# A change to a kernel

A Trainium2 kernel in raw Bass. Each change is traced through the code before it is run; then its result is given, and at the end why.

## The kernel

This version passes the check below. Parts that the changes do not touch are left out, as marked.

~~~python
import concourse.bass as bass
from concourse import mybir
from contextlib import ExitStack
FFN_ROWS = 256
def ffn_tiles(tokens, experts):
    return (2 * tokens + experts * (FFN_ROWS - 1)) // FFN_ROWS
def decoder_layer(nc, x, ctx_in, w_in, w_out, ln_g, ln_b, ln1_g, ln1_b, ln2_g, ln2_b,
                  w_q, w_kv, w_o, expert_w, w_g, b_g, rot_cos, rot_sin, batch_of, eye,
                  before, expert_ids, region_base, row_ids, tile_ids, x_rows, y_rows, out):
    F32 = mybir.dt.float32
    BF16 = mybir.dt.bfloat16
    I32 = mybir.dt.int32
# ... lines 13 to 16 left out
    B, S, D = x.shape
    P = 128
    BT = P // S
    NT = B // BT
    assert NT <= 256
    HD = 64
    H = w_q.shape[1] // HD
    HH = H // 2
    UP = HH // BT
    UNITS = 4
    ROT = D // 2
    HI_BITS = -(1 << 12)
    F32R = mybir.dt.float32r
    EPS_LN, EPS_L2 = 1e-5, 1e-6
    N = B * S
    E = w_g.shape[1]
    FC = (expert_w.shape[2] - D) // (2 * D + 1)
    F = FC * P
    W2_AT, B1_AT, B2_AT, W_ROW = F, F + FC * D, F + FC * (D + 1), F + FC * (D + 1) + D
    T = FFN_ROWS
    TB = T // P
    CAP = N + T
    NF = ffn_tiles(N, E)
    ROW = D + 2
    RING, W_RING, X_SLOTS = 4, 7, 8
    ZT = 4
    NZ = NT // ZT
    HALF = NT // 2
    AHEAD_TILES = 16
    assert 2 * HALF * P >= AHEAD_TILES * T + E * (T - 1)
    HALF_TILES = ffn_tiles(HALF * P, E)
    HALF_GROUPS = HALF // ZT
    BESIDE = HALF_GROUPS - 1
    MOST = 3 * NT // 4
    MOST_TILES = ffn_tiles(MOST * P, E)
    MOST_GROUPS = MOST // ZT
    KEPT = [HALF, MOST]
# ... lines 54 to 59 stand in the diff
    out_z = out.rearrange("(t b) s d -> t (b s) d", b=BT)
    ctx = ExitStack()
    with ctx:
        def sb(name, shape, dt=F32):
            return ctx.enter_context(nc.sbuf_tensor(name, shape, dt))
        def pb(name):
            return ctx.enter_context(nc.psum_tensor(name, [P, 512], F32))
        def sem(name):
            return ctx.enter_context(nc.semaphore(name))
        ident = sb("ident", [P, P])
        cosb = sb("cosb", [P, ROT])
        sinb = sb("sinb", [P, ROT])
        member = sb("member", [P, BT])
        m_half = sb("m_half", [P, ZT])
        gcol = sb("gcol", [P, 1])
        bcol = sb("bcol", [P, 1])
        g_ctx = sb("g_ctx", [P, 1])
        b_ctx = sb("b_ctx", [P, 1])
        g_lat = sb("g_lat", [P, 1])
        b_lat = sb("b_lat", [P, 1])
        winT_hi = sb("winT_hi", [P, 3 * D], F32R)
        winT_lo = sb("winT_lo", [P, 3 * D], F32R)
        woutT = sb("woutT", [P, D])
        score_hi = sb("score_hi", [P, H, D], F32R)
        score_lo = sb("score_lo", [P, H, D], F32R)
        value_w = sb("value_w", [P, H, D])
        win_raw = sb("win_raw", [P, 3, D])
        wout_raw = sb("wout_raw", [P, D])
        wq_raw = sb("wq_raw", [P, H * HD])
        wkv_raw = sb("wkv_raw", [P, 2 * H * HD])
        wo_raw = sb("wo_raw", [P, H // 2, D])
        wqT = sb("wqT", [P, H // 2, D])
        wkT = sb("wkT", [P, H // 2, D])
        wvT = sb("wvT", [P, H // 2, D])
        X_RING = 4
        x_raw = sb("x_raw", [P, X_RING, D])
        c_raw = sb("c_raw", [P, X_RING, D])
# ... lines 97 to 197 left out
        f_y = wvT[:].rearrange("p (q b) d -> p q b d", q=RING)
        e_y = t_flat.rearrange("p (q s c d) -> p q s c d", q=RING, s=2, c=ZT)
        e_z = [probs[:, 0], probs[:, 1], probs_n[:, 0], probs_n[:, 1]]
        e_out = value_w[:].rearrange("p (q c) d -> p q c d", c=ZT)
        e_st = sb("e_st", [P, RING, ZT, 6])
        e_mv = sb("e_mv", [P, RING, ZT, 2])
        e_ve = sb("e_ve", [P, RING, ZT])
        e_rs = sb("e_rs", [P, RING, ZT])
        e_nm = sb("e_nm", [P, RING, ZT])
        eps_ln = sb("eps_ln", [P, ZT])
        eps_l2 = sb("eps_l2", [P, ZT])
        eps_out = sb("eps_out", [P, ZT])
# ... lines 210 to 229 left out
            return chain_bank(j)[:, 256:384]
        B_XT = ps_b[:, 0:P]
        B_RANK = ps_b[:, 128:128 + E]
        B_GATE = ps_b[:, 144:144 + E]
        B_COUNT = ps_b[:, 160:160 + E]
        KV_BACK = ps_b[:, 256:512]
        F_XT = ps_u[:, 0:T]
        e_zp = [bank[:].rearrange("p (c d) -> p c d", c=ZT) for bank in (ps_s[0], ps_s[1], ps_pT, ps_a)]
        F_H = [ps_s, [ps_pT, ps_a]]
        F_Y = [ps_t[:, 0:TB * D], ps_o[:, 0:TB * D]]
        def KVT(j):
            return (ps_pT if 2 <= j < 4 else ps_u)[:, 0:BT * P]
        def U_BANK(n):
            return ps_t if n < 8 and n % 2 else ps_u
        s_norm = sem("s_norm")
        s_rot = sem("s_rot")
        s_lat = sem("s_lat")
        s_gate = sem("s_gate")
        s_place = sem("s_place")
        s_ident = sem("s_ident")
        s_win = sem("s_win")
        s_wq = sem("s_wq")
        s_wk = sem("s_wk")
        s_wv = sem("s_wv")
        s_wo = sem("s_wo")
        half_set = sem("half_set")
        win_kept = sem("win_kept")
        prep_ps = sem("prep_ps")
        prep_act = sem("prep_act")
        prep_dve = sem("prep_dve")
        x_in = [sem(f"x_in{q}") for q in range(X_RING)]
        c_in = [sem(f"c_in{q}") for q in range(X_RING)]
        names = """in_stats in_moments in_eps in_rstd x_hat_done c_hat_done xT_ps xnT_done xn_full_done xnT_lo_done qkv_ps qkv_done sq_done
        qk_eps qk_rstd rot_step kvp_done pick_done at_ps yT_done wo_ps
        neg_top_done g_lat_set kv_ps z1_done z1_stats z1_moments z1_eps z1_rstd x1_done l_hat_done
        kv_hi_done kv_lo_done kvT_ps kvT_done lT_done u_ps u_done s_ps max_done exp_done inv_done p_done pT_ps pT_hi_done pT_lo_done
        t_ps t_done o_ps z2_done z2_stats z2_moments z2_eps z2_rstd x2_done
# ... lines 267 to 273 stand in the diff
         kv_hi_done, kv_lo_done, kvT_ps, kvT_done, lT_done, u_ps, u_done, s_ps, max_done, exp_done, inv_done,
         p_done, pT_ps, pT_hi_done, pT_lo_done, t_ps, t_done, o_ps, z2_done, z2_stats, z2_moments, z2_eps, z2_rstd,
         x2_done, x2T_ps, x2T_done, gate_ps, logits_done, gexp_done,
# ... lines 277 to 283 stand in the diff
        pad_filled = [sem(f"pad_filled{q}") for q in range(PAD_RING)]
        dump_filled = sem("dump_filled")
        f_in = [sem(f"f_in{q}") for q in range(X_SLOTS)]
        fw_in = [sem(f"fw_in{q}") for q in range(W_RING)]
        y_routed = [sem(f"y_routed{q}") for q in range(RING)]
        e_in = [sem(f"e_in{q}") for q in range(RING)]
        def count(n):
            return max(n, 0) if isinstance(n, int) else n
        def settle(eng):
            eng.nop(nofuse=True)
        def periods(eng, period):
            for t in range(NT):
                period(t, t % 4)
        def on(t, lag):
            return not isinstance(t, int) or 0 <= t + lag < NT
        def unit_on(t, k):
            return not isinstance(t, int) or 0 <= 4 * t + k < UNITS * NT
        def pair_on(t, p):
            return on(t, 2 - p)
        def one(t):
            return bass.ds(t, 1)
        banks = [ps_s[0], ps_s[1], ps_pT, ps_b, ps_t]
        BANKS = len(banks)
        def turned_jobs(raw, lo, dst):
            return [("t", [raw[:, lo + (4 * g + c) * P:lo + (4 * g + c + 1) * P] for c in range(4)],
                     dst[:, 4 * g:4 * g + 4].rearrange("p c d -> p (c d)")) for g in range(2)]
        def heads_of(g, w):
            return w.rearrange("p (c r) d -> p c r d", r=2)[:, 4 * (g // 2):4 * (g // 2) + 4, g % 2]
        jobs = [("in", [win_raw[:, c] for c in range(3)] + [wout_raw[:]], None)]
        jobs += turned_jobs(wq_raw, 0, wqT) + turned_jobs(wkv_raw, 0, wkT)
        jobs += [("m", g, None) for g in range(4)]
        EARLY = len(jobs)
        jobs += turned_jobs(wkv_raw, H * HD, wvT)
        jobs += [("v", g, heads_of(g, value_w[:])) for g in range(4)]
        ACT_JOBS = [0, 2, 4, 5, 6, 7, 8, 9, 11, 13]
        DVE_JOBS = [1, 3, 5, 6, 7, 8, 10, 12, 14]
        def job_bank(at):
# ... lines 321 to 329 left out
        def _(sp):
            def load(j):
                q = j % X_RING
                sp.wait_ge(z1_done, count(j - (X_RING - 1)))
                sp.wait_ge(c_hat_done, count(j - (X_RING - 1)))
                sp.dma_start(x_raw[:, q:q + 1, :], x_t[one(j), :, :].rearrange("t p d -> p t d")).then_inc(x_in[q], 16)
                sp.dma_start(c_raw[:, q:q + 1, :], ctx_t[one(j), :, :].rearrange("t p d -> p t d")).then_inc(c_in[q], 16)
            sp.dma_start(ident[:], eye).then_inc(s_ident, 16)
            load(0)
            load(1)
            sp.dma_start(wq_raw[:], w_q).then_inc(s_wq, 16)
            sp.dma_start(wkv_raw[:, 0:H * HD], w_kv[:, 0:H * HD]).then_inc(s_wk, 16)
            load(2)
            load(3)
            sp.dma_start(wkv_raw[:, H * HD:2 * H * HD], w_kv[:, H * HD:2 * H * HD]).then_inc(s_wv, 16)
            sp.dma_start(wo_raw[:], w_o.rearrange("(c p) n -> p c n", p=P)).then_inc(s_wo, 16)
            sp.dma_start(tri[:], before).then_inc(s_place, 16)
            sp.dma_start(eids[:], expert_ids).then_inc(s_place, 16)
            sp.dma_start(rbase[:], region_base).then_inc(s_place, 16)
            sp.dma_start(tids[0:NF], tile_ids.rearrange("o i -> i o")).then_inc(s_place, 16)
            sp.wait_ge(pad_ready, 2)
            pad_rows = pad_row[:].rearrange("p (o d) -> p o d", o=1).to_broadcast([P, TB, ROW])
            sp.dma_start(x_rows[E * CAP:E * CAP + T, :].rearrange("(b p) d -> p b d", p=P), pad_rows).then_inc(dump_filled, 16)
# ... lines 353 to 355 left out
            def clear(n):
                q = n % PAD_RING
                sp.wait_ge(pad_filled[q], 16 * (n // PAD_RING))
                sp.dma_start(regions[n * P:(n + 1) * P], pad_row[:].rearrange("p (o d) -> p o d", o=1).to_broadcast([P, E, ROW])
# ... lines 360 to 364 left out
            periods(sp, period)
# ... lines 366 to 369 left out
            def rows_in(i):
                k, q = part_of(i), i % X_SLOTS
                base = sp.value_load(base_i[i:i + 1, k:k + 1], min_val=0, max_val=E * CAP)
                if i >= X_SLOTS:
                    sp.wait_ge(y_routed[(i - X_SLOTS) % RING], 16 * TB * ((i - X_SLOTS) // RING + 1))
                sp.dma_start(f_x[:, q], x_rows[bass.ds(base, T), :].rearrange("(p b) d -> p b d", p=P)).then_inc(f_in[q], 16)
            def weights_in(i):
                k, q = part_of(i), i % W_RING
                e = sp.value_load(exw_i[i:i + 1, k:k + 1], min_val=0, max_val=E - 1)
                if i < 3:
                    sp.wait_ge(s_ps, UNITS * (NT - 2))
                elif i < W_RING:
                    sp.wait_ge(s_ps, UNITS * NT)
                else:
                    sp.wait_ge(f_y_ps, i - (W_RING - 1))
                    sp.wait_ge(f_yb_done, i - (W_RING - 1))
                sp.dma_start(f_w[q].rearrange("p (o f) -> p o f", o=1),
                             expert_w[bass.ds(e, 1), :, :].rearrange("e p f -> p e f")).then_inc(fw_in[q], 16)
            def last_in(g):
                q = g % RING
                if RING <= g < BESIDE + RING:
                    sp.wait_ge(e_sum_done, g - (RING - 1))
                if g >= BESIDE + RING:
                    sp.wait_ge(e_psum_done, g - BESIDE - (RING - 1))
                if g in (0, HALF_GROUPS, MOST_GROUPS):
                    tiles = {0: HALF_TILES, HALF_GROUPS: MOST_TILES, MOST_GROUPS: NF}[g]
                    for n, s in enumerate(y_routed):
                        sp.wait_ge(s, 16 * TB * len(range(n, tiles, RING)))
                sp.dma_start(e_y[:, q].rearrange("p s c d -> p (s c) d"),
                             y_rows[bass.ds(g * (2 * ZT * P), 2 * ZT * P), :].rearrange("(p r) d -> p r d", p=P)
                             ).then_inc(e_in[q], 16)
            sp.wait_ge(tab_ready, 1)
            for i in range(3):
                rows_in(i)
            for i in range(3):
                weights_in(i)
            for i in range(3, NF):
                if i == AHEAD_TILES:
                    sp.wait_ge(tab_ready, 2)
                    for s in x_routed:
                        sp.wait_ge(s, 16 * NT)
                    for q, s in enumerate(pad_filled):
                        sp.wait_ge(s, 16 * len(range(q, CAP // P, PAD_RING)))
                    sp.wait_ge(dump_filled, 16)
                rows_in(i)
                weights_in(i)
                if i in IN_AT:
                    last_in(IN_AT.index(i))
            for g in range(BESIDE):
                if IN_AT[g] >= NF:
                    last_in(g)
            for g in range(BESIDE, NZ):
# ... lines 422 to 428 stand in the diff
        @block.gpsimd
        def _(pool):
            nc.gpsimd.memset(m_half[:], -0.5).then_inc(half_set, 1)
            nc.gpsimd.memset(eps_ln[:], EPS_LN).then_inc(half_set, 1)
            nc.gpsimd.memset(eps_out[:], 4 * EPS_LN).then_inc(half_set, 1)
            nc.gpsimd.memset(eps_l2[:], EPS_L2).then_inc(half_set, 1)
            nc.gpsimd.memset(eps_x1[:, 0:1], EPS_LN / 4).then_inc(half_set, 1)
            nc.gpsimd.memset(eps_x1[:, 1:2], EPS_LN * EPS_LN / (4 * (1 + EPS_LN))).then_inc(half_set, 1)
            nc.gpsimd.iota(rids[:].rearrange("p (g c) s -> p g c s", c=ZT), pattern=[[2 * ZT * P, NZ], [1, ZT], [ZT, 2]],
                           base=0, channel_multiplier=2 * ZT).then_inc(half_set, 1)
            for dst, src in ((g_ctx, ln1_g), (b_ctx, ln1_b), (g_lat, ln2_g), (b_lat, ln2_b)):
                pool.dma_start(dst[:], src.rearrange("(p o) -> p o", o=1)).then_inc(s_lat, 16)
            pool.dma_start(wg_sb[:], w_g).then_inc(s_gate, 16)
            pool.dma_start(bg_sb[:], b_g.rearrange("(o d) -> o d", o=1).to_broadcast([P, E])).then_inc(s_gate, 16)
            def rstd(var, ve, rs, eps, moments, n_moments, eps_done, rstd_done, j):
                pool.wait_ge(moments, n_moments)
                nc.gpsimd.tensor_tensor(ve, var, eps[:, 0:var.shape[-1]], ALU.add).then_inc(eps_done, 1)
                pool.wait_ge(eps_done, j + 1)
                nc.gpsimd.tensor_tensor(rs, ve, m_half[:, 0:rs.shape[-1]], ALU.pow).then_inc(rstd_done, 1)
            def scale(t, k):
                n, sl = t * 4 + k, k % 2
                pool.wait_ge(inv_done, n + 1)
                pool.wait_ge(pT_ps, count(n - 1))
                nc.gpsimd.tensor_tensor(
                    probs_n[:, sl], probs[:, sl],
                    inv_sum[:, sl, :].rearrange("p (u o) -> p u o", o=1).to_broadcast([P, UP, P]),
                    ALU.mult).then_inc(p_done, 1)
            def route(j, q, sl):
                pool.wait_ge(rows_kept, j + 1)
                pool.wait_ge(rids_kept, j + 1)
                pool.wait_ge(weight_done, j + 1)
                pool.wait_ge(pos_done, j + 1)
                pool.wait_ge(pad_filled[j % PAD_RING], 16 * (j // PAD_RING + 1))
                settle(pool)
                pool.indirect_dma_start(
                    out=x_rows, out_offset=bass.IndirectOffsetOnAxis(ap=pos_i[:, q, sl:sl + 1].bitcast(U32), axis=0),
                    in_=routed[:, q, sl], in_offset=None, bounds_check=E * CAP - 1,
                    oob_is_err=False).then_inc(x_routed[q], 16)
            def gate_mask(j):
                q = j % 2
                pool.wait_ge(picked_done, j + 1)
                pool.wait_ge(rank_ps, count(j - 1))
                nc.gpsimd.tensor_tensor(mask[:, q], picked[:, q, 0], picked[:, q, 1], ALU.add).then_inc(mask_done, 1)
            def seen_add(j):
# ... lines 473 to 475 left out
                pool.wait_ge(rank_ps, count(j))
                nc.gpsimd.tensor_tensor(seen[:, 1 - q], seen[:, q], mask[:, q], ALU.add).then_inc(seen_done, 1)
            def routed_rows(j):
                q = j % 2
                pool.wait_ge(x_routed[q], count((j - q) * 16))
# ... lines 481 to 503 left out
            def ctx_hat(j):
                q = j % 2
                pool.wait_ge(in_rstd, j + 1)
                pool.wait_ge(kvT_ps, count(j - 1))
                nc.gpsimd.tensor_scalar(c_hat[:, q], c_raw[:, j % X_RING], mv_in[:, q, 1, 0:1], rs_in[:, q, 1:2],
                                        ALU.subtract, ALU.mult).then_inc(c_hat_done, 1)
            def latent_hat(j):
                q = j % 2
                pool.wait_ge(z1_rstd, j + 1)
                nc.gpsimd.tensor_scalar(l_hat[:, q], z1[:, q], mv_z1[:, q, 0:1], rs_z1[:, q, 1:2],
                                        ALU.subtract, ALU.mult).then_inc(l_hat_done, 1)
# ... lines 515 to 573 left out
            def result_out(i):
                q = i % RING
# ... lines 576 to 581 left out
            def sum_rows(g):
                q = g % RING
                pool.wait_ge(e_in[q], 16 * (g // RING + 1))
                pool.wait_ge(e_out_done, count(ZT * g - ZT * (RING - 1)))
                nc.gpsimd.tensor_tensor(e_z[q], e_y[:, q, 0], e_y[:, q, 1], ALU.add).then_inc(e_sum_done, 1)
            def out_rstds(g):
                q = g % RING
                rstd(e_mv[:, q, :, 1], e_ve[:, q], e_rs[:, q], eps_out, e_moments, ZT * (g + 1), e_eps, e_rstd, g)
# ... lines 590 to 619 left out
            for g in range(BESIDE, NZ):
                out_rstds(g)
        @block.scalar
        def _(act):
# ... lines 624 to 666 left out
            def keep_rows(j):
                act.wait_ge(kv_ps, j + 1)
                act.wait_ge(t_ps, count(4 * (j - 3)))
# ... lines 670 to 676 left out
            def exps(t, k):
                n, sl = t * 4 + k, k % 2
                act.wait_ge(max_done, n + 1)
                act.wait_ge(p_done, count(n - 1))
# ... lines 681 to 684 left out
            def round_pT(t, k):
                m, ss = t * 4 + (k - 1), (k - 1) % 2
                act.wait_ge(pT_ps, m + 1)
                act.wait_ge(t_ps, count(m - 1))
# ... lines 689 to 705 left out
            def upper_weights(i):
                act.wait_ge(fw_in[i % W_RING], 16 * (i // W_RING + 1))
                act.wait_ge(f_h_ps, count((i - 1) * (FC // 2)))
                nc.scalar.activation(f_w1_hi[:, i % 2], f_w[i % W_RING][:, 0:F], ACT.Copy).then_inc(f_w1_hi_done, 1)
            def upper_rows(i):
                act.wait_ge(f_xT_ps, i + 1)
                act.wait_ge(f_h_ps, count((i - 1) * (FC // 2)))
# ... lines 713 to 757 left out
            keep_kvT(1)
            x_turned(2)
            keep_prepared(7)
            keep_qkv(2)
            x_turned(3)
            keep_prepared(8)
            keep_qkv(3)
            keep_u(0)
            keep_rows(0)
            keep_u(1)
            keep_u(2)
            keep_rows(1)
            keep_u(3)
            keep_u(4)
            x_turned(4)
            keep_u(5)
            keep_qkv(4)
            keep_kvT(2)
            keep_u(6)
            keep_u(7)
            keep_kvT(3)
            periods(act, period)
            def gelus(i):
                act.wait_ge(fw_in[i % W_RING], 16 * (i // W_RING + 1))
                for c in range(FC):
                    act.wait_ge(f_h_ps, i * (FC // 2) + (c // 2 + 1))
                    if c == 0:
                        act.wait_ge(f_y_ps, count(i - 1))
                    nc.scalar.activation(f_h[:, i % 2, c], F_H[i % 2][c // 2][:, (c % 2) * T:(c % 2 + 1) * T], ACT.Gelu,
                                         bias=f_w[i % W_RING][:, B1_AT + c:B1_AT + c + 1]).then_inc(f_h_done, 1)
            def norm_out(g):
                q = g % RING
                z = e_z[q] if g < BESIDE else e_zp[q]
                act.wait_ge(e_nm_done, g + 1)
                act.wait_ge(s_out[q], 16 * (g // RING))
                for c in range(ZT):
                    nc.scalar.activation(e_out[:, q, c], z[:, c], ACT.Identity, scale=e_rs[:, q, c:c + 1],
# ... lines 795 to 801 stand in the diff
            round_pT(NT, 0)
            gate_exps(NT - 3)
            keep_t(NT, 1, NT % 2)
            nc.scalar.activation(sq_junk[:, 0, 0:1], eps_ln[:, 0:1], ACT.Gelu)
            for i in range(NF + 7):
                if i + 1 < NF:
                    upper_rows(i + 1)
                    upper_weights(i + 1)
                if i < NF:
                    gelus(i)
                if i == 0:
                    keep_x2T(NT - 2)
                if i == 3:
                    keep_x2T(NT - 1)
                if i == 5:
                    gate_exps(NT - 2)
                    gate_exps(NT - 1)
                if i - 5 in SUM_AT:
                    norm_out(SUM_AT.index(i - 5))
# ... lines 821 to 826 stand in the diff
        @block.vector
        def _(dve):
            nc.vector.memset(pad_row[:, 0:D + 1], 0.0).then_inc(pad_ready, 1)
            nc.vector.memset(pad_row[:, D + 1:D + 2].bitcast(I32), 2 * N).then_inc(pad_ready, 1)
            nc.vector.memset(ones[:], 1.0).then_inc(pad_ready, 1)
            nc.vector.memset(ones_row[:], 1.0).then_inc(pad_ready, 1)
            nc.vector.memset(list_at[:, 0], 0.0).then_inc(pad_ready, 1)
            nc.vector.memset(list_row[:, 1, LISTS:LISTS + 1], float(E * CAP)).then_inc(pad_ready, 1)
            nc.vector.memset(seen[:, 0], 0.0).then_inc(seen_done, 1)
            def keep_prepared(at):
                kind, g, dst = jobs[at]
                bank = job_bank(at)
                if kind == "m":
                    dve.wait_ge(prep_act, ACT_JOBS.index(at) + 1)
                    nc.vector.scalar_tensor_tensor(heads_of(g, score_lo[:]), bank[:].rearrange("p (c d) -> p c d", c=4), QS_SCALE,
                                                   heads_of(g, score_hi[:]).bitcast(F32), ALU.mult, ALU.subtract).then_inc(prep_dve, 1)
                    return
                dve.wait_ge(prep_ps, at + 1)
                if kind == "t":
                    nc.vector.tensor_copy(dst, bank[:]).then_inc(prep_dve, 1)
                else:
                    nc.vector.tensor_copy(dst, bank[:].rearrange("p (c d) -> p c d", c=4)).then_inc(prep_dve, 1)
            def in_sums(j):
                dve.wait_ge(x_in[j % X_RING], 16 * (j // X_RING + 1))
                settle(dve)
                nc.vector.bn_stats(st_in[:, j % 2, 0], x_raw[:, j % X_RING]).then_inc(in_stats, 1)
                dve.wait_ge(c_in[j % X_RING], 16 * (j // X_RING + 1))
                settle(dve)
                nc.vector.bn_stats(st_in[:, j % 2, 1], c_raw[:, j % X_RING]).then_inc(in_stats, 1)
            def in_mean(j, i):
                dve.wait_ge(in_stats, 2 * j + i + 1)
                settle(dve)
                nc.vector.bn_aggr(mv_in[:, j % 2, i], st_in[:, j % 2, i]).then_inc(in_moments, 1)
            def in_hats(j):
                dve.wait_ge(in_rstd, j + 1)
                nc.vector.tensor_scalar(x_hat[:, j % 2], x_raw[:, j % X_RING], mv_in[:, j % 2, 0, 0:1], rs_in[:, j % 2, 0:1],
                                        ALU.subtract, ALU.mult).then_inc(x_hat_done, 1)
            def x_full(j):
                dve.wait_ge(xnT_done, j + 1)
                nc.vector.tensor_scalar(xn_full[:, j % 2], A_XT(j), gcol[:, 0:1], bcol[:, 0:1],
                                        ALU.mult, ALU.add).then_inc(xn_full_done, 1)
            def qk(j):
                return qkv[:, j % 2, 0:2 * D].rearrange("p (w d) -> p w d", w=2)[:, :, 0:ROT]
            def rot_turn(j):
# ... lines 871 to 874 left out
                for i in range(2):
                    nc.vector.tensor_tensor(trn[:, :, :, i], pairs[:, :, :, 1 - i],
                                            sn[:, :, :, i].to_broadcast([P, 2, ROT // 2]), ALU.mult).then_inc(rot_step, 1)
            def rot_cos_part(j):
                dve.wait_ge(rot_step, 4 * j + 2)
                nc.vector.tensor_tensor(qk(j), qk(j), cosb[:].rearrange("p (o d) -> p o d", o=1).to_broadcast([P, 2, ROT]),
                                        ALU.mult).then_inc(rot_step, 1)
            def rot_add(j):
                dve.wait_ge(rot_step, 4 * j + 3)
                nc.vector.tensor_tensor(qk(j), qk(j), turned[:, j % 2], ALU.add).then_inc(rot_step, 1)
            def pick_keys(j):
                dve.wait_ge(qk_rstd, j + 1)
                nc.vector.tensor_scalar(k_pick[:, j % 2], member[:], rs_qk[:, j % 2, 1:2], None, ALU.mult).then_inc(pick_done, 1)
            def kv_product(j):
                dve.wait_ge(rot_step, 4 * j + 4)
                nc.vector.tensor_tensor(kv_prod[:, j % 2], qkv[:, j % 2, D:2 * D], qkv[:, j % 2, 2 * D:3 * D],
                                        ALU.mult).then_inc(kvp_done, 1)
            def scale_queries(j):
                dve.wait_ge(at_ps, j + 1)
                for b in range(BT):
                    nc.vector.tensor_scalar(yT[:, j % 2, b * S:(b + 1) * S], A_QT(j)[:, b * S:(b + 1) * S],
                                            A_AT(j)[:, b:b + 1], None, ALU.mult).then_inc(yT_done, 1)
            def z1_sum(j):
                dve.wait_ge(wo_ps, j + 1)
                dve.wait_ge(qk_rstd, j + 1)
                nc.vector.scalar_tensor_tensor(z1[:, j % 2], A_O(j), rs_qk[:, j % 2, 0:1], x_raw[:, j % X_RING], ALU.mult, ALU.add).then_inc(z1_done, 1)
# ... lines 901 to 908 left out
            def x1_norm(j):
                dve.wait_ge(z1_rstd, j + 1)
                nc.vector.tensor_scalar(rows[:, j % ROWS_RING], z1[:, j % 2], mv_z1[:, j % 2, 0:1], rs_z1[:, j % 2, 0:1],
                                        ALU.subtract, ALU.mult).then_inc(x1_done, 1)
# ... lines 913 to 928 left out
            def keep_counts(n):
                then(nc.vector.tensor_copy(cnt_f[:, n, 0], B_COUNT))
                then(nc.vector.tensor_scalar(cnt_f[:, n, 1], B_COUNT, float(T - 1), None, ALU.add))
# ... lines 932 to 942 left out
            def list_rows(n, lists):
# ... lines 944 to 946 left out
                then(nc.vector.tensor_tensor_scan(list_end[:, n, 0:m], ones_row[:, 0:m], length, 0.0, ALU.mult, ALU.add))
                then(nc.vector.tensor_tensor(list_off[:, n, 0:m], at, list_end[:, n, 0:m], ALU.subtract))
                then(nc.vector.tensor_tensor(list_off[:, n, 0:m], list_off[:, n, 0:m], length, ALU.add))
                then(nc.vector.scalar_tensor_tensor(list_row[:, n, 0:m].rearrange("p (l e) -> p l e", e=E),
                                                    list_off[:, n, 0:m].rearrange("p (l e) -> p l e", e=E), float(T),
                                                    rbase[:].rearrange("p (o e) -> p o e", o=1).to_broadcast([P, lists, E]),
                                                    ALU.mult, ALU.add))
            def tile_rows(n, m):
                then(nc.vector.tensor_tensor(row_step[:, n, 0:m], list_row[:, n, 1:m + 1], list_row[:, n, 0:m], ALU.subtract))
                then(nc.vector.tensor_scalar(past[0:NF, n, 0:m], list_end[0:NF, n, 0:m], tids[0:NF, 0:1], None, ALU.is_le))
                then(nc.vector.tensor_tensor(past_step[0:NF, n, 0:m], past[0:NF, n, 0:m], row_step[0:NF, n, 0:m], ALU.mult))
                then(nc.vector.tensor_reduce(row_sum[0:NF, n:n + 1], past_step[0:NF, n, 0:m], axis=AX.X, op=ALU.add))
                then(nc.vector.tensor_reduce(list_f[0:NF, n:n + 1], past[0:NF, n, 0:m], axis=AX.X, op=ALU.add))
            def tile_table(n):
                then(nc.vector.tensor_scalar(base_f[0:NF, n:n + 1], row_sum[0:NF, n:n + 1], tid_rows[0:NF, 0:1], float(E * CAP),
                                             ALU.add, ALU.min))
# ... lines 963 to 966 left out
            def rest_rows(i):
# ... lines 968 to 970 left out
                dve.wait_ge(f_h_ps, count((i - 1) * (FC // 2)))
                nc.vector.tensor_tensor(f_xT_lo[:, i % 2], F_XT, f_xT_hi[:, i % 2].bitcast(F32), ALU.subtract).then_inc(f_xT_lo_done, 1)
            def rest_weights(i):
                dve.wait_ge(f_w1_hi_done, i + 1)
                dve.wait_ge(f_h_ps, count((i - 1) * (FC // 2)))
                nc.vector.tensor_tensor(f_w1_lo[:, i % 2], f_w[i % W_RING][:, 0:F], f_w1_hi[:, i % 2].bitcast(F32),
                                        ALU.subtract).then_inc(f_w1_lo_done, 1)
            def period(t, c, part=None):
                p = c % 2
                p3, p2, p1 = (p + 3) % 2, p, (p + 1) % 2
                def row_max(k):
                    n, sl = t * 4 + k, k % 2
                    dve.wait_ge(s_ps, n + 1)
                    dve.wait_ge(exp_done, count(n - 1))
# ... lines 985 to 994 left out
                def z2_sum():
                    dve.wait_ge(o_ps, t - 1)
                    dve.wait_ge(x1_done, t - 1)
                    nc.vector.tensor_tensor(z2[:, p], ps_o[:, 0:D], rows[:, (t - 2) % ROWS_RING], ALU.add).then_inc(z2_done, 1)
# ... lines 999 to 1006 left out
                def x2_norm():
                    dve.wait_ge(z2_rstd, t - 1)
                    nc.vector.tensor_scalar(rows[:, (t - 2) % ROWS_RING], z2[:, p], mv_z2[:, p, 0:1], rs_z2[:, p, 0:1],
                                            ALU.subtract, ALU.mult).then_inc(x2_done, 1)
                def gate_logits():
                    dve.wait_ge(gate_ps, t - 2)
                    nc.vector.tensor_tensor(logits[:, p3], B_GATE, bg_sb[:], ALU.add).then_inc(logits_done, 1)
# ... lines 1014 to 1017 left out
                def gate_shift():
                    dve.wait_ge(top_done, t - 2)
                    nc.vector.tensor_scalar(neg_top[:, p3], top[:, p3, 0:1], -1.0, None, ALU.mult).then_inc(neg_top_done, 1)
# ... lines 1021 to 1030 left out
                def gate_picked():
                    dve.wait_ge(atf_done, t - 2)
                    dve.wait_ge(mask_done, count(t - 4))
# ... lines 1034 to 1036 left out
                def route_rows():
                    dve.wait_ge(x_routed[p], (t - (p + 4)) * 16)
                    dve.wait_ge(den_i_done, t - 3)
                    nc.vector.tensor_scalar(routed[:, p, :, D], gexp[:, p], den_i[:, p, 0:1], 2.0,
                                            ALU.mult, ALU.mult).then_inc(weight_done, 1)
                def place_all():
# ... lines 1043 to 1045 left out
                    nc.vector.tensor_tensor(pos_all[:, p], B_RANK, rbase[:], ALU.add).then_inc(pos_all_done, 1)
                def place_picked():
                    dve.wait_ge(pos_all_done, t - 3)
                    nc.vector.tensor_tensor(pos_sel[:, p], picked[:, p], pos_all[:, p:p + 1].to_broadcast([P, 2, E]),
                                            ALU.mult).then_inc(pos_sel_done, 1)
                def place_sum():
                    dve.wait_ge(pos_sel_done, t - 3)
                    nc.vector.tensor_reduce(pos_f[:, p], pos_sel[:, p], axis=AX.X, op=ALU.add).then_inc(pos_f_done, 1)
# ... lines 1054 to 1192 left out
            def stats(j):
                dve.wait_ge(c_hat_done, count(j - 1))
# ... lines 1195 to 1218 left out
            nc.vector.tensor_scalar(g_lat[:], g_lat[:], (1 + EPS_LN) ** -0.5, None, ALU.mult).then_inc(g_lat_set, 1)
# ... lines 1220 to 1261 left out
            nc.vector.tensor_scalar(tid_rows[0:NF], tids[0:NF], float(T), None, ALU.mult).then_inc(pad_ready, 1)
            rotate(4)
            x1_norm(3)
            pick(4)
            split_latents(2)
            scale_queries(4)
            periods(dve, period)
            def result(i):
                q = i % RING
                dve.wait_ge(f_y_ps, i + 1)
                dve.wait_ge(f_y_done, count(TB * i - TB))
                nc.vector.tensor_tensor(f_yb[:, i % 2], F_Y[i % 2].rearrange("p (b d) -> p b d", d=D),
                                        f_w[i % W_RING][:, B2_AT:B2_AT + D].rearrange("p (o d) -> p o d", o=1).to_broadcast([P, TB, D]),
                                        ALU.add).then_inc(f_yb_done, 1)
                dve.wait_ge(y_routed[q], 16 * TB * (i // RING))
                dve.wait_ge(f_yb_done, i + 1)
                for b in range(TB):
                    nc.vector.scalar_tensor_tensor(f_y[:, q, b], f_yb[:, i % 2, b], f_x[:, i % X_SLOTS, b, D:D + 1],
                                                   f_x[:, i % X_SLOTS, b, 0:D], ALU.mult, ALU.add).then_inc(f_y_done, 1)
            def ffn(i):
                if i + 1 < NF:
                    rest_rows(i + 1)
                    rest_weights(i + 1)
                if i:
                    result(i - 1)
            def out_stats(g):
                q = g % RING
                z = e_z[q] if g < BESIDE else e_zp[q]
                if g < BESIDE:
                    dve.wait_ge(e_sum_done, g + 1)
                else:
                    dve.wait_ge(e_psum_done, g - BESIDE + 1)
                for c in range(ZT):
                    nc.vector.bn_stats(e_st[:, q, c], z[:, c]).then_inc(e_stats, 1)
                for c in range(ZT):
                    dve.wait_ge(e_stats, g * ZT + (c + 1))
                    settle(dve)
                    nc.vector.bn_aggr(e_mv[:, q, c], e_st[:, q, c]).then_inc(e_moments, 1)
            def out_shift(g):
# ... lines 1301 to 1306 stand in the diff
            period(NT, 0, "x2")
            period(NT, 0, "place")
            period(NT, 0, "ids")
            ffn(0)
            period(NT, 0, "inverse")
            period(NT, 0, "rows")
            ffn(1)
            period(NT + 1, 1, "z2")
            period(NT + 1, 1, "gate")
            period(NT + 1, 1, "ids")
            ffn(2)
            period(NT + 1, 1, "x2")
            period(NT + 1, 1, "place")
            period(NT + 1, 1, "rows")
            ffn(3)
            ffn(4)
            period(NT + 2, 2, "gate")
            period(NT + 2, 2, "ids")
            ffn(5)
            period(NT + 2, 2, "place")
            ffn(6)
            period(NT + 3, 3, "place")
            period(NT + 1, 1, "inverse")
            period(NT + 2, 2, "inverse")
            period(NT + 2, 2, "rows")
            period(NT + 3, 3, "rows")
            ffn(7)
            dve.wait_ge(rank_ps, NT + 1)
            keep_counts(2)
            count_tiles(2)
            then(nc.vector.tensor_tensor(list_len[:, 3], nt_f[:, 2, 1], nt_f[:, 1, 1], ALU.subtract))
            ffn(8)
            list_rows(1, 4)
            ffn(9)
            tile_rows(1, LISTS)
            tile_table(1)
            for i in range(10, NF + 6):
                if i < NF:
                    ffn(i)
                if i == NF:
                    result(NF - 1)
                if i - 3 in SUM_AT:
# ... lines 1349 to 1361 stand in the diff
            pe.wait_ge(s_win, 32)
            def prepare(at):
                kind, what, _ = jobs[at]
                bank = job_bank(at)
                if at == 1:
                    pe.wait_ge(s_wq, 16)
                if at == 3:
                    pe.wait_ge(s_wk, 16)
                if at == 5:
                    for kept in range(1, 5):
                        pe.wait_ge(*prep_kept(kept))
                if BANKS <= at < EARLY:
                    pe.wait_ge(*prep_kept(at - BANKS))
                if at == EARLY:
                    pe.wait_ge(s_wv, 16)
                    pe.wait_ge(z1_done, 4)
                if at == EARLY + 1:
                    pe.wait_ge(u_done, 8)
                if at == EARLY + 2:
                    pe.wait_ge(s_wo, 16)
                    pe.wait_ge(*prep_kept(EARLY))
                    pe.wait_ge(*prep_kept(EARLY + 1))
                if at > EARLY + 2:
                    pe.wait_ge(*prep_kept(at - 1))
                for c in range(4):
                    o = bank[:, c * P:(c + 1) * P]
                    if kind in ("in", "t"):
                        last = nc.tensor.transpose(o, what[c], ident[:])
                        continue
                    h = 8 * (what // 2) + 2 * c + what % 2
                    e = slice((h % 2) * HD, (h % 2 + 1) * HD)
                    if kind == "m":
                        last = nc.tensor.matmul(o, wqT[e, h // 2], wkT[e, h // 2], start=True, stop=True)
                    else:
                        last = nc.tensor.matmul(o, wvT[e, h // 2], wo_raw[e, h // 2], start=True, stop=True)
                last.then_inc(prep_ps, 1)
            def score(t, k, c):
# ... lines 1399 to 1403 left out
                pe.wait_ge(exp_done, count(n - 1))
# ... lines 1405 to 1442 left out
            def latents_part(n):
# ... lines 1444 to 1448 left out
                pe.wait_ge(u_done, n if n >= 8 else count(n - 1))
# ... lines 1450 to 1458 left out
            def turn_x(j):
                pe.wait_ge(x_hat_done, j + 1)
                pe.wait_ge(z1_done, count(j if j >= FILL else j - 1))
# ... lines 1462 to 1503 left out
            def turn_x2(t):
                pe.wait_ge(x2_done, t - 1)
                pe.wait_ge(pos_all_done, count(t - 3))
# ... lines 1507 to 1516 left out
            def period(t, c):
                p = c % 2
                for k in range(UNITS):
# ... lines 1520 to 1550 left out
                    if k == 1 and on(t, 2):
                        pe.wait_ge(logits_done, count(t - 2))
# ... lines 1553 to 1615 left out
            periods(pe, period)
            def hidden(i):
                pe.wait_ge(fw_in[i % W_RING], 16 * (i // W_RING + 1))
                pe.wait_ge(f_xT_hi_done, i + 1)
                pe.wait_ge(f_xT_lo_done, i + 1)
                pe.wait_ge(f_w1_hi_done, i + 1)
                pe.wait_ge(f_w1_lo_done, i + 1)
                if i == 0:
                    pe.wait_ge(exp_done, UNITS * NT)
                if i == 1:
                    pe.wait_ge(pT_lo_done, UNITS * NT)
                pe.wait_ge(f_h_done, count(i * FC - FC))
                for c in range(FC):
                    h = F_H[i % 2][c // 2][:, (c % 2) * T:(c % 2 + 1) * T]
                    part = slice(c * P, (c + 1) * P)
                    nc.tensor.matmul(h, f_w1_hi[:, i % 2, part], f_xT_hi[:, i % 2], start=True, stop=False)
                    nc.tensor.matmul(h, f_w1_hi[:, i % 2, part], f_xT_lo[:, i % 2], start=False, stop=False)
                    done = nc.tensor.matmul(h, f_w1_lo[:, i % 2, part], f_xT_hi[:, i % 2], start=False, stop=True)
                    if c % 2:
                        done.then_inc(f_h_ps, 1)
            def result(i):
                pe.wait_ge(f_h_done, i * FC + FC)
                if i == 1:
                    pe.wait_ge(z2_done, NT)
                pe.wait_ge(f_yb_done, count(i - 1))
                for b in range(TB):
                    for c in range(FC):
                        last = nc.tensor.matmul(F_Y[i % 2][:, b * D:(b + 1) * D], f_h[:, i % 2, c, b * P:(b + 1) * P],
                                                f_w[i % W_RING][:, W2_AT + c * D:W2_AT + (c + 1) * D], start=(c == 0), stop=(c == FC - 1))
                last.then_inc(f_y_ps, 1)
            def ffn(i):
                if i + 1 < NF:
                    rowsT(i + 1)
                hidden(i)
                if i:
                    result(i - 1)
            def sum_rows(g):
# ... lines 1653 to 1659 stand in the diff
            weigh(NT, 0, 0)
            gate(NT)
            turn_probs(NT, 0)
            out_part(NT, 1, 0)
            weigh(NT, 1, 0)
            rank(NT)
            ffn(0)
            out_part(NT, 2, 0)
            out_part(NT, 3, 0)
            turn_x2(NT)
            ffn(1)
            gate(NT + 1)
            ffn(2)
            rank(NT + 1)
            ffn(3)
            turn_x2(NT + 1)
            ffn(4)
            gate(NT + 2)
            ffn(5)
            rank(NT + 2)
            ffn(6)
            rank(NT + 3)
            ffn(7)
            pe.wait_ge(pos_all_done, NT)
            pe.wait_ge(seen_done, NT + 1)
            nc.tensor.matmul(B_COUNT, ones[:], seen[:, NT % 2], start=True, stop=True).then_inc(rank_ps, 1)
            for i in range(8, NF):
                ffn(i)
            result(NF - 1)
            for g in range(BESIDE, NZ):
                sum_rows(g)
_ARGS = {
    "x": "x", "ctx_in": "ctx_1024", "w_in": "L0_attn_W_in", "w_out": "L0_attn_W_out", "ln_g": "L0_attn_ln_g",
    "ln_b": "L0_attn_ln_b", "ln1_g": "L0_xattn_ln1_g", "ln1_b": "L0_xattn_ln1_b", "ln2_g": "L0_xattn_ln2_g",
    "ln2_b": "L0_xattn_ln2_b", "w_q": "L0_xattn_Wq", "w_kv": "L0_xattn_Wkv", "w_o": "L0_xattn_Wo",
    "w_g": "L0_ffn_Wg", "b_g": "L0_ffn_bg",
}
# ... lines 1697 to 1751 left out
~~~

## The check

Each version is built for the chip and then run in the instruction-level simulator with its race detector on. The run must end, and the outputs must be finite and agree with the reference within bounds. A version can fail by a data race, a semaphore race, a deadlock, NaN or inf, wrong values, a read of memory that it has not written, or a refusal by the build. The simulator fills memory that was never written with NaN and refuses most reads of bytes that still belong to an earlier tile.

## Change 1, to the kernel above

~~~diff
--- before.py
+++ after.py
@@ -54,6 +54,11 @@
     LISTS = 4 * E
     IN_AT = [HALF_TILES + X_SLOTS + 7 * g // 2 for g in range(BESIDE)]
     SUM_AT = [i - 4 for i in IN_AT]
+    ON_DVE = range(BESIDE + 2, NZ, 2)
+    def by_act(g):
+        return ZT * (g - len([d for d in ON_DVE if d < g]))
+    def by_dve(g):
+        return ZT * len([d for d in ON_DVE if d < g])
     QS_SCALE = 1.0 / HD ** 0.5
     x_t = x.rearrange("(t b) s d -> t (b s) d", b=BT)
     ctx_t = ctx_in.rearrange("(t b) s d -> t (b s) d", b=BT)
@@ -267,7 +272,7 @@
         x2T_ps x2T_done gate_ps logits_done gexp_done top_done top_at_done den_i_done
         weight_done atf_done picked_done mask_done seen_done rows_kept rids_kept rank_ps pos_all_done pos_sel_done pos_f_done
         pos_done pad_ready tab tab_ready f_xT_ps f_xT_hi_done f_xT_lo_done f_w1_hi_done f_w1_lo_done f_h_ps f_h_done f_y_ps f_yb_done f_y_done
-        e_sum_done e_psum_done e_stats e_moments e_eps e_rstd e_nm_done e_out_done""".split()
+        e_sum_done e_psum_done e_stats e_moments e_eps e_rstd e_nm_done e_out_done e_dve_done""".split()
         (in_stats, in_moments, in_eps, in_rstd, x_hat_done, c_hat_done, xT_ps, xnT_done, xn_full_done, xnT_lo_done, qkv_ps, qkv_done, sq_done,
          qk_eps, qk_rstd, rot_step, kvp_done, pick_done, at_ps, yT_done, wo_ps,
          neg_top_done, g_lat_set, kv_ps, z1_done, z1_stats, z1_moments, z1_eps, z1_rstd, x1_done, l_hat_done,
@@ -277,7 +282,7 @@
          top_done, top_at_done, den_i_done, weight_done, atf_done, picked_done, mask_done, seen_done, rows_kept,
          rids_kept, rank_ps, pos_all_done, pos_sel_done, pos_f_done, pos_done, pad_ready, tab,
          tab_ready, f_xT_ps, f_xT_hi_done, f_xT_lo_done, f_w1_hi_done, f_w1_lo_done, f_h_ps, f_h_done, f_y_ps, f_yb_done, f_y_done, e_sum_done, e_psum_done, e_stats,
-         e_moments, e_eps, e_rstd, e_nm_done, e_out_done) = [sem(n) for n in names]
+         e_moments, e_eps, e_rstd, e_nm_done, e_out_done, e_dve_done) = [sem(n) for n in names]
         s_out = [sem(f"s_out{q}") for q in range(RING)]
         x_routed = [sem("x_routed0"), sem("x_routed1")]
         PAD_RING = 4
@@ -422,7 +427,10 @@
                 last_in(g)
             for g in range(MOST_GROUPS, NZ):
                 q = g % RING
-                sp.wait_ge(e_out_done, ZT * g + ZT)
+                if g in ON_DVE:
+                    sp.wait_ge(e_dve_done, by_dve(g + 1))
+                else:
+                    sp.wait_ge(e_out_done, by_act(g + 1))
                 sp.dma_start(out_z[bass.ds(g * ZT, ZT), :, :].rearrange("t p d -> p t d"), e_out[:, q]).then_inc(s_out[q], 16)
             for q in range(RING):
                 sp.wait_ge(s_out[q], 16 * (NZ // RING))
@@ -795,7 +803,7 @@
                                          bias=e_nm[:, q, c:c + 1]).then_inc(e_out_done, 1)
             def store_out(g):
                 q = g % RING
-                act.wait_ge(e_out_done, ZT * g + ZT)
+                act.wait_ge(e_out_done, by_act(g + 1))
                 settle(act)
                 act.dma_start(out_z[bass.ds(g * ZT, ZT), :, :].rearrange("t p d -> p t d"), e_out[:, q]).then_inc(s_out[q], 16)
             keep_t(NT, 0, NT % 2)
@@ -821,6 +829,8 @@
                 if i - 6 in SUM_AT:
                     store_out(SUM_AT.index(i - 6))
             for g in range(BESIDE, NZ):
+                if g in ON_DVE:
+                    continue
                 norm_out(g)
                 if g < MOST_GROUPS:
                     store_out(g)
@@ -1301,6 +1311,13 @@
                 q = g % RING
                 dve.wait_ge(e_rstd, g + 1)
                 nc.vector.scalar_tensor_tensor(e_nm[:, q], e_mv[:, q, :, 0], -1.0, e_rs[:, q], ALU.mult, ALU.mult).then_inc(e_nm_done, 1)
+            def norm_out(g):
+                q = g % RING
+                dve.wait_ge(e_nm_done, g + 1)
+                dve.wait_ge(s_out[q], 16 * (g // RING))
+                for c in range(ZT):
+                    nc.vector.tensor_scalar(e_out[:, q, c], e_zp[q][:, c], e_rs[:, q, c:c + 1], e_nm[:, q, c:c + 1],
+                                            ALU.mult, ALU.add).then_inc(e_dve_done, 1)
             period(NT, 0, "z2")
             period(NT, 0, "gate")
             period(NT, 0, "turned")
@@ -1349,13 +1366,17 @@
                     out_stats(SUM_AT.index(i - 3))
                 if i - 4 in SUM_AT:
                     out_shift(SUM_AT.index(i - 4))
+            def finish(g):
+                out_shift(g)
+                if g in ON_DVE:
+                    norm_out(g)
             for g in range(BESIDE, NZ):
                 out_stats(g)
                 if g > BESIDE and g != MOST_GROUPS:
-                    out_shift(g - 1)
+                    finish(g - 1)
                 if g == MOST_GROUPS - 1:
-                    out_shift(g)
-            out_shift(NZ - 1)
+                    finish(g)
+            finish(NZ - 1)
         @block.tensor
         def _(pe):
             pe.wait_ge(s_ident, 16)
@@ -1653,7 +1674,8 @@
                 q = g % RING
                 pe.wait_ge(e_in[q], 16 * (g // RING + 1))
                 pe.wait_ge(f_h_done, NF * FC)
-                pe.wait_ge(e_out_done, count(ZT * g - ZT * (RING - 1)))
+                pe.wait_ge(e_out_done, by_act(g - RING + 1))
+                pe.wait_ge(e_dve_done, by_dve(g - RING + 1))
                 z = e_zp[q].rearrange("p c d -> p (c d)")
                 nc.tensor.matmul(z, ident[:], e_y[:, q, 0].rearrange("p c d -> p (c d)"), start=True, stop=False)
                 nc.tensor.matmul(z, ident[:], e_y[:, q, 1].rearrange("p c d -> p (c d)"), start=False, stop=True).then_inc(e_psum_done, 1)
~~~

### Trace

1. The diff, in its order.
- Constants: `ON_DVE = range(BESIDE + 2, NZ, 2)`, with `by_act(g)` and `by_dve(g)` counting four increments per group on each side.
- Names: a new semaphore `e_dve_done`, appended both to the string and to the tuple.
- SP tail, `range(MOST_GROUPS, NZ)`: the wait before each store becomes `e_dve_done` or `e_out_done`.
- ACT `store_out`: the wait value becomes `by_act(g + 1)`.
- ACT tail, `range(BESIDE, NZ)`: `if g in ON_DVE: continue` precedes both `norm_out(g)` and the conditional `store_out(g)`.
- DVE: a new `norm_out`, reading PSUM `e_zp[q]`, `e_rs` and `e_nm`, writing `e_out[:, q]`.
- DVE tail: `finish` replaces `out_shift`.
- PE `sum_rows`: two waits, `by_act(g - RING + 1)` and `by_dve(g - RING + 1)`.

2. Sizes. NT is not printed as a number. The bank view `p (c d)` with c = ZT = 4 over 512 columns gives D = 128. The assert `2 * HALF * P >= AHEAD_TILES * T + E * (T - 1)` reads 256·HALF >= 4096 + 255·E, so HALF exceeds 16 and NT exceeds 32. Take NT = 64: NZ = 16, HALF_GROUPS = 8, BESIDE = 7, MOST_GROUPS = 12. Then ON_DVE = 9, 11, 13, 15. For NT = 128: NZ = 32, BESIDE = 15, MOST_GROUPS = 24, ON_DVE = 17, 19, ..., 31.

3. Names. The string adds one name at the end and the tuple adds one at the end, so the pairing of names stays aligned.

4. Count helpers. by_act(7) = 28, by_act(9) = 36, by_act(10) = 4·(10 − 1) = 36, by_act(12) = 4·(12 − 2) = 40 (groups 9 and 11 are less than 12), by_act(13) = 44. ACT normalises 0 to 8, 10, 12, 14, so after group 12 its total is 11·4 = 44. by_dve(10) = 4, by_dve(12) = 8, by_dve(14) = 12. The counts match the increments. Each semaphore is raised by one engine only, in its queue order. The Pool wait in `sum_rows`, `ZT * g - ZT * (RING - 1)`, keeps the old form; its call sites are in lines left out. For g < BESIDE it asks at most 4·(6 − 3) = 12, where by_act is still 4g.

5. PE reuse of PSUM. Does `sum_rows(13)` overwrite bank `e_zp[1]` while DVE still reads group 9? It waits for `e_out_done` >= by_act(10) = 36 and `e_dve_done` >= by_dve(10) = 4, the latter being group 9's four reads. At g = 7 the values are by_act(4) = 16 and by_dve(4) = 0. The first wait and the second together cover all groups up to g − 4, so the bank is free.

6. DVE operands. `tensor_scalar` takes one PSUM tensor `e_zp[q][:, c]` as fp32, two [P, 1] fp32 scalars from SBUF, and an SBUF output. The Trainium skill's page on PSUM allows VectorE one tensor input from PSUM and does not count pointer scalars. Both scalars share a dtype, as the VectorE page requires. `dve.wait_ge(e_nm_done, g + 1)` sits between the write of `e_nm` and its read as a scalar, and that write itself follows `e_rstd`, so the stale scalar case does not arise.

7. Slots of the statistics. Could Pool rewrite `e_rs[:, 1]` for group 13 while DVE reads it for group 9? Pool waits for `e_moments` >= 56. Those increments come from DVE after `e_psum_done` >= 7 (13 − 7 + 1), and PE's `sum_rows(13)` waited for `e_dve_done` >= 4. The chain closes it, and likewise for `e_mv` and `e_nm`.

8. DVE tail order. g = 7: stats only. g = 8: stats, finish(7). g = 10: stats, finish(9) with norm_out(9). g = 11: finish(10), then finish(11), since 11 = MOST_GROUPS − 1. g = 12: stats alone. g = 13: finish(12). g = 14: stats(14), finish(13). At the end, finish(15). Every group is finished once.

9. Output slots. DVE's `norm_out` has `dve.wait_ge(s_out[q], 16 * (g // RING))`. Who raises `s_out[1]`? Stores of groups 1, 5, 9, 13, one DMA of 16 each. Groups 1 and 5 are below BESIDE and are stored in the ACT main loop by `store_out(SUM_AT.index(i - 6))`. norm_out(9) wants 32 and gets 32.

10. Who stores group 9? On ACT, the tail now runs
`if g in ON_DVE: continue`, then `norm_out(g)`, then `if g < MOST_GROUPS: store_out(g)`.
For g = 9 the `continue` skips the store as well as the normalisation. On SP the store loop is `for g in range(MOST_GROUPS, NZ)`, which begins at 12. DVE's `finish` has `out_shift` and `norm_out` and no DMA. The ACT block ends at that loop, since `@block.vector` follows. The unchanged Pool lines left out are not shown to store it. Moreover, the previous version stored group 9 from ACT. So groups 9 and 11 are normalised into `e_out` and never sent out.

11. Consequence. norm_out(13) on DVE waits for `s_out[1]` >= 16·(13 // 4) = 48. Raised so far: groups 1 and 5, total 32. Group 13's own store, on SP, waits for `e_dve_done` >= by_dve(14) = 12, which needs norm_out(13). DVE stands at this wait for ever; SP, in queue order, stops at group 13. Even without that cycle, SP's last wait `sp.wait_ge(s_out[q], 16 * (NZ // RING))` asks 64 for q = 1 and at most 48 could arrive.

12. Does it depend on NT? At NT = 128, groups 17, 19, 21, 23 lie below 24 and lose their store. norm_out(21) wants 16·5 = 80 in `s_out[1]`, and groups 1, 5, 9, 13 give 64. For NT above 32, BESIDE + 2 is about NT/8 + 1 and MOST_GROUPS about 3·NT/16, so the first ON_DVE group lies below MOST_GROUPS at both sizes traced.

13. Anything met earlier? ACT norm_out(10) wants `s_out[2]` >= 32, from groups 2 and 6. ACT norm_out(12) wants `s_out[0]` >= 48, from 0, 4, 8, all stored by ACT. Nothing before the hang reads unordered bytes: steps 5 and 7 close the PSUM and statistic slots.

14. Weighing. Counts, operands and slot reuse hold. The missing stores of the odd groups between BESIDE + 2 and MOST_GROUPS starve `s_out[1]` and `s_out[3]` on every schedule. The outputs would be incomplete too, but the run cannot reach a comparison. The forecast is a deadlock, with DVE's `norm_out` waiting on `s_out[q]`.

Verdict before the run: it deadlocks (chance of passing: 3 in 100).

### Result

The version deadlocked.

~~~text
DeadlockException: Deadlock detected!
simulate(): machine quiescent with 15 timeline(s) still parked — deadlock:
  Core 0: DVE waits for SP, SP waits for DVE.
  Core 0: DVE is stuck at I-22003 (TensorScalarPtr, kernel.py:1319): s_out1 (Sem222) is 32 and must be >= 48. SP I-2689 (DMACopy, kernel.py:434) would add 16, but SP is stuck at it.
  Core 0: SP is stuck at I-2689 (DM
~~~

## Trying a fix

Steps 10 and 11 found this fault: the message's DVE line shows `s_out1` at 32 below 48, `norm_out(13)`'s wait. The SP line is cut. ACT must skip only normalisation, then store groups 9 and 11 after `e_dve_done`, keeping the early stores there.

~~~diff
--- before.py
+++ after.py
@@ -804,5 +804,8 @@
             def store_out(g):
                 q = g % RING
-                act.wait_ge(e_out_done, by_act(g + 1))
+                if g in ON_DVE:
+                    act.wait_ge(e_dve_done, by_dve(g + 1))
+                else:
+                    act.wait_ge(e_out_done, by_act(g + 1))
                 settle(act)
                 act.dma_start(out_z[bass.ds(g * ZT, ZT), :, :].rearrange("t p d -> p t d"), e_out[:, q]).then_inc(s_out[q], 16)
@@ -830,7 +833,6 @@
                     store_out(SUM_AT.index(i - 6))
             for g in range(BESIDE, NZ):
-                if g in ON_DVE:
-                    continue
-                norm_out(g)
+                if g not in ON_DVE:
+                    norm_out(g)
                 if g < MOST_GROUPS:
                     store_out(g)
~~~

Group 9's store raises `s_out[1]` to 48, so `norm_out(13)` can run; group 11 does the same for `s_out[3]`, and every slot ends at 64. The new risk is ACT waiting on DVE. `norm_out(9)` follows `out_stats(10)`, whose PE sum needs only `by_act(7)`, and `norm_out(11)` follows `out_stats(11)`, which needs `by_act(8)`; ACT has reached both counts, so no cycle appears. A fault in left-out lines or in the unreached tail remains possible. Chance of passing: 90 in 100.

The patched version passed the check.

The run confirms that no wait is left short and that outputs agree; it was not run on a chip. The patch cures the fault, with DVE's share kept. ACT now waits for DVE's `norm_out(9)` before its own `norm_out(10)`, but that order already held: `norm_out(10)` waits for `e_nm_done` >= 11, which `out_shift(10)` raises, and that comes after `norm_out(9)` in DVE's queue. The forecast's "needs only `by_act(7)`" is false: `sum_rows(10)` also waits for `e_in[q]` and `f_h_done`. Neither hunk was tested alone.

## Why change 1 failed

The rule comes from the code: every group must raise `s_out[q]` by 16 once, because `norm_out` on both engines counts `g // RING` earlier stores of the slot. Before the change, ACT ran both `norm_out(g)` and `store_out(g)` for every group below MOST_GROUPS, from BESIDE on back to back in its tail loop, and SP stored the rest. A chip would hang as well, since the code leaves that semaphore short on any schedule (not run on a chip).

The trace in hindsight. The forecast of a deadlock was right. Step 10 decided it, by following what the `continue` skips, and step 11 named the very wait reported. Step 2's NT = 64 was an assumption; the message's numbers agree with it, while step 12's figures for NT = 128 were not run. Step 10 also leaned on left-out Pool lines not storing group 9, which the stuck value supports. The failing run did reach the slot reuse of steps 5 and 7: DVE passes `out_stats(13)` and `out_shift(13)` before it stops in `norm_out(13)`. Group 15's `out_shift` and `norm_out` come after that stop; the passing run of the patched version covers them too. The further shortfall in step 11, at SP's final wait, has the same cause and is gone in the patched version.

To carry over. When a loop iteration's work moves to another engine by a `continue`, list everything the skipped body did, here the store as well as the normalisation, and recount every semaphore that those actions raised.
